# A change to a kernel

A Trainium2 kernel in raw Bass. Each change is traced through the code before it is run; then its result is given, and at the end why.

## The inputs

From the reference program:

~~~python
kernel_name = 'mk_recurrent_d1_jaxref_r8_6585af'
_drawn_inputs = setup_inputs
def setup_inputs(seed: int=0):
    np.random.seed(seed)
    _w = jnp.asarray
    def _L0_attn_setup():
        import jax, jax.numpy as jnp
        import numpy as np
        B, N, D_MODEL, H, D_HEAD = (1, 256, 128, 16, 64)
        A0, A1, LIM = (1.0, 1.0, 1.0)
        def _fastmax_causal_p1(q, k, v):
            qn = jnp.max(jnp.linalg.norm(q, axis=-1), axis=-1)[..., None, None]
            kn = jnp.max(jnp.linalg.norm(k, axis=-1), axis=-1)[..., None, None]
            q = LIM * q / qn
            k = LIM * k / kn
            n = q.shape[2]
            kv = jnp.cumsum(k[..., :, None] * v[..., None, :], axis=2)
            num = A0 * jnp.cumsum(v, axis=2) + A1 * jnp.einsum('bhnd,bhnde->bhne', q, kv)
            ksum = jnp.cumsum(k, axis=2)
            den = A0 * jnp.arange(1, n + 1, dtype=q.dtype) + A1 * jnp.einsum('bhnd,bhnd->bhn', q, ksum)
            return num / den[..., None]
        key = jax.random.key(seed)
        ks = jax.random.split(key, 6)
        s = 1.0 / np.sqrt(D_MODEL).astype(np.float32)
        return {'X': jax.random.normal(ks[0], (B, N, D_MODEL), jnp.float32), 'Wq': jax.random.normal(ks[1], (H * D_HEAD, D_MODEL), jnp.float32) * s, 'Wk': jax.random.normal(ks[2], (H * D_HEAD, D_MODEL), jnp.float32) * s, 'Wv': jax.random.normal(ks[3], (H * D_HEAD, D_MODEL), jnp.float32) * s, 'Wo': jax.random.normal(ks[4], (D_MODEL, H * D_HEAD), jnp.float32) * s, 'bo': jnp.zeros((D_MODEL,), jnp.float32)}
    _L0_attn_in = _L0_attn_setup()
    def _L0_ffn_setup():
        import jax, jax.numpy as jnp
        import numpy as np
        DIM = 128
        HIDDEN = 384
        SCALE = 1.0 / 127.0
        def _dequant(w_int, dtype):
            return w_int.astype(dtype) * jnp.asarray(SCALE, dtype)
        key = jax.random.key(seed)
        k_x, k_g, k_u, k_d = jax.random.split(key, 4)
        x = jax.random.normal(k_x, (4, 256, DIM), dtype=jnp.float32)
        w_gate = jax.random.randint(k_g, (HIDDEN, DIM), -127, 128, dtype=jnp.int32)
        w_up = jax.random.randint(k_u, (HIDDEN, DIM), -127, 128, dtype=jnp.int32)
        w_down = jax.random.randint(k_d, (DIM, HIDDEN), -127, 128, dtype=jnp.int32)
        return {'x': x, 'w_gate': w_gate, 'w_up': w_up, 'w_down': w_down}
    _L0_ffn_in = _L0_ffn_setup()
    _d = {'L0_attn_X': _L0_attn_in['X'], 'L0_attn_Wq': _L0_attn_in['Wq'], 'L0_attn_Wk': _L0_attn_in['Wk'], 'L0_attn_Wv': _L0_attn_in['Wv'], 'L0_attn_Wo': _L0_attn_in['Wo'], 'L0_attn_bo': _L0_attn_in['bo'], 'L0_ffn_w_gate': _L0_ffn_in['w_gate'], 'L0_ffn_w_up': _L0_ffn_in['w_up'], 'L0_ffn_w_down': _L0_ffn_in['w_down']}
    _x0 = _d['L0_attn_X']
    _d['L0_attn_X'] = jax.random.normal(jax.random.fold_in(jax.random.key(seed), 1), (16, 512, 128), dtype=_x0.dtype)
    del _x0
    return _d
def setup_inputs(seed=0):
    import zlib
    import numpy as np
    out = dict(_drawn_inputs(seed))
    spreads = {'L0_attn_bo': (0.0, 0.1)}
    factors = {}
    for name, (base, spread) in spreads.items():
        noise = np.random.default_rng([zlib.crc32(name.encode()), seed]).standard_normal(out[name].shape)
        drawn = base * np.exp(spread * noise) if base else spread * noise
        out[name] = jnp.asarray(drawn.astype(out[name].dtype))
    for name, factor in factors.items():
        out[name] = (out[name] * factor).astype(out[name].dtype)
    return out
~~~

## The kernel

This version passes the check below. Parts that the changes do not touch are left out, as marked.

~~~python
from contextlib import ExitStack
import concourse.bass as bass
from concourse import mybir
ALU = mybir.AluOpType
ACT = mybir.ActivationFunctionType
AX = mybir.AxisListType
F32 = mybir.dt.float32
F32R = mybir.dt.float32r
F16 = mybir.dt.float16
I32 = mybir.dt.int32
P = 128
DH = 64
VE = DH + 2
LN_EPS = 1e-5
DEQUANT = 1.0 / 127.0
V_LOG = 0
O_LOG = 8
Q_SCALE = 64.0
K_SCALE = 4.0
W_SCALE = Q_SCALE * K_SCALE
def build(nc, X, WqT, WkT, WvT, WoT, bo, WgT, WuT, WdT, out):
    NB, N, D = X.shape
    HD = WqT.shape[1]
    FF = WgT.shape[1]
    C = N // P
    NP = HD // P
    NF = FF // P
    NH = 2 * NP
    HH = HD // 2
# ... lines 30 to 32 left out
    with ExitStack() as ctx:
        def sb(name, shape, dt=F32):
            return ctx.enter_context(nc.sbuf_tensor(name, shape, dt))
        def pb(name):
            return ctx.enter_context(nc.psum_tensor(name, [P, 512], F32))
        def sem(name):
            return ctx.enter_context(nc.semaphore(name))
# ... lines 40 to 55 left out
        wo_p = [sb(f"wo_{x}", [P, NP, D], F16) for x in ("hi", "lo")]
# ... lines 57 to 119 left out
        k_sq = sb("k_sq", [P, N])
        q_hi = sb("q_hi", [P, 2, N], F16)
        q_lo = sb("q_lo", [P, 2, N], F16)
        k_hi = sb("k_hi", [P, N], F16)
        k_lo = sb("k_lo", [P, N], F16)
        k_tok = sb("k_tok", [P, 2, 3, P], F16)
        v_hi = sb("v_hi", [P, 2, C, NP, VE], F16)
        v_lo = sb("v_lo", [P, 2, C, NP, VE], F16)
        state_hi = sb("state_hi", [P, 3, VE], F16)
        state_lo = sb("state_lo", [P, 3, VE], F16)
        weights = sb("weights", [P, 2, C, P])
        w_hi = sb("w_hi", [P, 2, C, P], F16)
        w_lo = sb("w_lo", [P, 2, C, P], F16)
        norm_cols = sb("norm_cols", [P, 4])
        norm_sq = sb("norm_sq", [P, 2])
        norm_inv = sb("norm_inv", [P, 2])
        rden = sb("rden", [P, 2, C, 1])
        o = sb("o", [P, C, 2, DH])
        o_hi = sb("o_hi", [P, C, 2, DH], F16)
        o_lo = sb("o_lo", [P, C, 2, DH], F16)
        oT_hi = sb("oT_hi", [P, C, P], F16)
        oT_lo = sb("oT_lo", [P, C, P], F16)
        b_s = [pb("b_s0"), pb("b_s1")]
        b_q = pb("b_q")
        b_k = pb("b_k")
        b_n = pb("b_n")
        b_t = pb("b_t")
        b_x = pb("b_x")
        b_y = pb("b_y")
        def o_bank(h):
            return b_s[h][:, 0:C * VE].rearrange("p (c e) -> p c e", c=C)
        norms_ps_view = b_n[:, 0:N // 2]
        spread_ps = b_n[:, 256:260]
        norm_max_ps = b_n[:, 262:263]
# ... lines 154 to 205 left out
        xc_lo_ready = sem("xc_lo_ready")
# ... lines 207 to 226 left out
        state_ps = sem("state_ps")
        state_hi_ready = sem("state_hi_ready")
        state_lo_ready = sem("state_lo_ready")
        scores_ps = sem("scores_ps")
        weights_ready = sem("weights_ready")
        w_hi_ready = [sem("w_hi_ready0"), sem("w_hi_ready1")]
        w_lo_ready = [sem("w_lo_ready0"), sem("w_lo_ready1")]
        o_ps = sem("o_ps")
        rden_ready = sem("rden_ready")
        o_ready = sem("o_ready")
        o_hi_ready = sem("o_hi_ready")
        o_lo_ready = sem("o_lo_ready")
        oT_hi_in = sem("oT_hi_in")
        oT_lo_in = sem("oT_lo_in")
        y_part = sem("y_part")
        mixed_ready = sem("mixed_ready")
        gate_h_ps = sem("gate_h_ps")
        silu_h_ready = sem("silu_h_ready")
        up_ps = sem("up_ps")
        hidden_ready = sem("hidden_ready")
        hid_hi_ready = sem("hid_hi_ready")
        hid_lo_ready = sem("hid_lo_ready")
        ffn_ps = sem("ffn_ps")
        gate_ready = sem("gate_ready")
        final_ps = sem("final_ps")
        out_ready = sem("out_ready")
        halves = [slice(i * HH, (i + 1) * HH) for i in range(2)]
        TURNS = 2 * 16
        def some(count):
            return count > 0
        def batches(body):
            for b in range(NB):
                body(b, b == 0, b == NB - 1)
        block = ctx.enter_context(nc.Block())
        @block.sync
        def _(sp):
            def load_x(b):
                sp.dma_start(x_in[:, :, :], x_dram[b]).then_inc(x_loaded, 16)
            def load_residual(b):
                if some(b):
                    sp.wait_ge(out_ready, b)
                sp.dma_start(x_res[:, :, :], x_dram[b]).then_inc(res_loaded, 16)
            def store(b):
                sp.wait_ge(out_ready, b + 1)
                sp.dma_start(out_dram[b], out_sb[:, :, :]).then_inc(out_stored, 16)
            def turn_keys(n):
                if some(n):
                    sp.wait_ge(state_ps, n)
                sp.wait_ge(k_hi_ready, n + 1)
                sp.dma_start(k_tok[:, 0], k_hi[:, 0:3 * P], transpose=True).then_inc(k_tok_in, 16)
                sp.wait_ge(k_lo_ready, n + 1)
                sp.dma_start(k_tok[:, 1], k_lo[:, 0:3 * P], transpose=True).then_inc(k_tok_in, 16)
            def turn_outputs(u):
                if some(u):
                    sp.wait_ge(y_part, u)
                sp.wait_ge(o_hi_ready, u + 1)
                sp.dma_start(oT_hi[:, :, :], o_hi[:, :, :, :].rearrange("p c h e -> p (c h e)"), transpose=True)\
                    .then_inc(oT_hi_in, 16)
                sp.wait_ge(o_lo_ready, u + 1)
                sp.dma_start(oT_lo[:, :, :], o_lo[:, :, :, :].rearrange("p c h e -> p (c h e)"), transpose=True)\
                    .then_inc(oT_lo_in, 16)
            load_x(0)
            sp.dma_start(wv[:, :], WvT).then_inc(wv_in, 16)
            sp.dma_start(wq[:, :], WqT).then_inc(wq_in, 16)
            sp.dma_start(wk[:, :], WkT).then_inc(wk_in, 16)
            sp.dma_start(wg_i[:, :], WgT).then_inc(ffn_in, 16)
            sp.dma_start(wu_i[:, :], WuT).then_inc(ffn_in, 16)
            sp.dma_start(wd_i[:, :, :], WdT.rearrange("(t p) d -> p t d", p=P)).then_inc(ffn_in, 16)
            sp.dma_start(wo[:, :, :], WoT.rearrange("(t p) d -> p t d", p=P)).then_inc(wo_in, 16)
            sp.dma_start(bo_col[:, :], bo.rearrange("(p o) -> p o", o=1)).then_inc(wo_in, 16)
            sp.wait_ge(xn_ready, 1)
            load_x(1)
            load_residual(0)
            turn_keys(0)
            def body(b, first, last):
                for t in range(NP):
                    u = b * NP + t
                    if not (first and t == 0):
                        turn_outputs(u - 1)
                    if t == 2:
                        if not first:
                            store(b - 1)
                            load_residual(b)
                        if b + 2 < NB:
                            sp.wait_ge(xn_ready, b + 2)
                            load_x(b + 2)
                    if not (last and t == NP - 1):
                        turn_keys(u + 1)
            batches(body)
            turn_outputs(NB * NP - 1)
            store(NB - 1)
            sp.wait_ge(out_stored, 16 * NB)
        @block.gpsimd
        def _(pool):
# ... lines 321 to 333 left out
            def ln_rstd_of(b):
                pool.wait_ge(var_ready, b + 1)
                pool.tensor_tensor(ln_rstd[:, :], ln_var[:, :], minus_half[:, :], ALU.pow).then_inc(rstd_ready, 1)
            def invert_norms(n):
                pool.wait_ge(norm_sq_ready, n + 1)
                if some(n):
                    pool.wait_ge(k_lo_ready, n)
                pool.tensor_tensor(norm_inv[:, :], norm_sq[:, :], minus_half[:, 0:2], ALU.pow)\
                    .then_inc(norm_inv_ready, 1)
            def split_weights(u, h):
                pool.wait_ge(w_hi_ready[h], u + 1)
                if some(2 * u):
                    pool.wait_ge(o_ps, 2 * u)
                pool.tensor_tensor(w_lo[:, h], weights[:, h], w_hi[:, h], ALU.subtract).then_inc(w_lo_ready[h], 1)
            def outputs_lo(u):
                pool.wait_ge(o_hi_ready, u + 1)
                if some(u):
                    pool.wait_ge(oT_lo_in, 16 * u)
                pool.tensor_tensor(o_lo[:, :, :, :], o[:, :, :, :], o_hi[:, :, :, :], ALU.subtract)\
                    .then_inc(o_lo_ready, 1)
            def hidden_lo(b, f):
                pool.wait_ge(hid_hi_ready, b * NF + f + 1)
                pool.tensor_tensor(hid_lo[:, f, :], hidden[:, (b * NF + f) % 2], hid_hi[:, f, :].bitcast(F32),
                                   ALU.subtract).then_inc(hid_lo_ready, 1)
            pool.wait_ge(fill_ready, 2)
            ln_rstd_of(0)
            for h in range(2):
                pool.wait_ge(pool_const, 2 + h)
                pool.memset(head_sum[h * DH:(h + 1) * DH, h:h + 1], 1.0).then_inc(pool_const, 1)
            for g in range(4):
                quadrant = slice(32 * g, 32 * g + 32)
# ... lines 365 to 367 left out
                for h in range(2):
                    cols = head_rows[quadrant, h * DH:(h + 1) * DH]
                    pool.affine_select(out=cols, in_=cols, compare_op=ALU.not_equal, fill=1.0, base=-h,
                                       pattern=[[0, DH]], channel_multiplier=1).then_inc(pool_const, 1)
            pool.wait_ge(pool_const, 16)
            for c in range(3):
                pool.memset(before_chunk[:, c, c:3], 1.0).then_inc(pool_const, 1)
                pool.memset(before_chunk[:, c, 32 + c:32 + 3], 1.0).then_inc(pool_const, 1)
            pool.memset(ones_r[:, :].bitcast(F32), 1.0).then_inc(pool_const, 1)
            pool.memset(v_hi[:, :, :, :, DH:VE], 1.0).then_inc(v_filled, 1)
            pool.memset(v_lo[:, :, :, :, DH:VE], 0.0).then_inc(v_filled, 1)
            pool.memset(vs[:, :, :, :], 0.0).then_inc(rows_filled, 1)
            pool.memset(chunk_rows[:, :, :], 0.0).then_inc(rows_filled, 1)
# ... lines 381 to 398 left out
            for i, (lo, w, hi) in enumerate((
                    (wg_p[1][:, :], wg[:, :], wg_p[0][:, :]), (wu_p[1][:, :], wu[:, :], wu_p[0][:, :]),
                    (wd_p[1][:, :, :], wd[:, :, :], wd_p[0][:, :, :]))):
                pool.wait_ge(ffn_hi_ready, i + 1)
                pool.tensor_tensor(lo, w, hi.bitcast(F32), ALU.subtract).then_inc(ffn_lo_ready, 1)
            def body(b, first, last):
                for t in range(NP):
                    u = b * NP + t
# ... lines 407 to 418 left out
                    if first and t == 0:
                        pool.wait_ge(wo_hi_ready, 1)
                        pool.tensor_tensor(wo_p[1][:, :, :], wo_t[:, :, :], wo_p[0][:, :, :],
                                           ALU.subtract).then_inc(wo_lo_ready, 1)
            batches(body)
            outputs_lo(NB * NP - 1)
        CONSTS = 23
        @block.tensor
        def _(pe):
            def split_product(out_ps, stationary, moving, start=True, stop=True):
                (s_hi, s_lo), (m_hi, m_lo) = stationary, moving
                pe.matmul(out_ps, s_hi, m_hi, start=start, stop=False, skip_group_check=True)
                pe.matmul(out_ps, s_hi, m_lo, start=False, stop=False, skip_group_check=True)
                return pe.matmul(out_ps, s_lo, m_hi, start=False, stop=stop, skip_group_check=True)
            def tile(parts, t):
                return [w[:, t * P:(t + 1) * P] for w in parts]
            def x_of(b):
                return (x_hi[b % 2][:, :], x_lo[b % 2][:, :])
            def qk_weights(half):
                pe.wait_ge(wq_hi_ready, half)
                pe.wait_ge(wq_lo_ready, half)
                pe.wait_ge(wk_hi_ready, half)
                pe.wait_ge(wk_lo_ready, half)
            def v_weights(half):
                pe.wait_ge(wv_hi_ready, half)
                pe.wait_ge(wv_lo_ready, half)
            def ffn_weights(count):
                pe.wait_ge(ffn_hi_ready, count)
                pe.wait_ge(ffn_lo_ready, count)
            def project_qk(n):
                t = n % NP
                if some(n):
                    pe.wait_ge(q_lo_ready, n)
                split_product(b_q[:, :], tile(wq_p, t), x_of(n // NP)).then_inc(q_ps, 1)
                if some(n):
                    pe.wait_ge(k_lo_ready, n)
                split_product(b_k[:, :], tile(wk_p, t), x_of(n // NP)).then_inc(k_ps, 1)
            def values(b, half, c):
                split_product(b_x[:, :], tile((x_hi[b % 2], x_lo[b % 2]), c), [w[:, halves[half]] for w in wv_p])\
                    .then_inc(v_ps, 1)
            def norms(n):
                pe.wait_ge(q_sq_ready, n + 1)
                pe.wait_ge(k_sq_ready, n + 1)
                if some(n):
                    pe.wait_ge(norm_sq_ready, n)
                for g in range(4):
                    sq = (q_sq, k_sq)[g // 2]
                    mm = pe.matmul(norms_ps_view[32 * g:32 * g + 32], head_sum[:, :],
                                   sq[:, (g % 2) * (N // 2):(g % 2 + 1) * (N // 2)], start=True, stop=True)
                mm.then_inc(norms_ps, 1)
            def spread_norms(n):
                pe.wait_ge(norm_cols_ready, n + 1)
                pe.matmul(spread_ps, head_rows[:, :], norm_cols[:, :], start=True, stop=True)\
                    .then_inc(spread_done, 1)
# ... lines 473 to 485 left out
            def scores(u):
# ... lines 487 to 490 left out
                for c in range(C):
                    cols = slice(c * P, (c + 1) * P)
                    for p, (k_part, q_part) in enumerate(((k_hi, q_hi), (k_hi, q_lo), (k_lo, q_hi))):
                        for h in range(2):
                            rows = slice(h * DH, (h + 1) * DH)
                            mm = pe.matmul(b_s[h][:, cols], k_part[rows, cols], q_part[rows, u % 2, cols],
                                           start=(p == 0), stop=(p == 2), skip_group_check=True)
                            if c == C - 1 and p == 2:
                                mm.then_inc(scores_ps, 1)
            def sums_before(u):
                pe.wait_ge(weights_ready, 2 * u + 2)
                for c in range(1, C):
                    for h in range(2):
                        pe.matmul(o_bank(h)[:, c], chunk_pick[:, c - 1], vs[:, (u // NP) % 2, 2 * (u % NP) + h],
                                  start=(c == 1), stop=False, skip_group_check=True)
            def attend_before(u):
                pe.wait_ge(state_hi_ready, u + 1)
                pe.wait_ge(state_lo_ready, u + 1)
                for c in range(1, C):
                    cols = slice(c * P, (c + 1) * P)
                    for q_part, s_part in ((q_hi, state_hi), (q_hi, state_lo), (q_lo, state_hi)):
                        for h in range(2):
                            rows = slice(h * DH, (h + 1) * DH)
                            pe.matmul(o_bank(h)[:, c], q_part[rows, u % 2, cols], s_part[rows, c - 1],
                                      start=False, stop=False, skip_group_check=True)
            def attend_own(u, h, half, pair):
                pe.wait_ge(w_lo_ready[h], u + 1)
                for c in range(C):
                    for p, (w_part, v_part) in enumerate(((w_hi, v_hi), (w_hi, v_lo), (w_lo, v_hi))):
                        mm = pe.matmul(o_bank(h)[:, c], w_part[:, h, c], v_part[:, half, c, 2 * pair + h, :],
                                       start=False, stop=(c == C - 1 and p == 2), skip_group_check=True)
                mm.then_inc(o_ps, 1)
            def project_out(u, mixed_before):
                t = u % NP
                pe.wait_ge(oT_hi_in, 16 * (u + 1))
                pe.wait_ge(oT_lo_in, 16 * (u + 1))
                if t == 0 and some(mixed_before):
                    pe.wait_ge(mixed_ready, mixed_before)
                split_product(b_y[:, :], [w[:, t, :] for w in wo_p], (oT_hi[:, :, :], oT_lo[:, :, :]),
                              start=(t == 0), stop=(t == NP - 1)).then_inc(y_part, 1)
            def ffn_gate(b, f):
                split_product(b_n[:, :], tile(wg_p, f), x_of(b)).then_inc(gate_h_ps, 1)
            def ffn_up(b, f):
                split_product(b_n[:, :], tile(wu_p, f), x_of(b)).then_inc(up_ps, 1)
            def ffn_down(b):
                for f in range(NF):
                    pe.wait_ge(hid_hi_ready, b * NF + f + 1)
                    pe.wait_ge(hid_lo_ready, b * NF + f + 1)
                    mm = split_product(b_n[:, :], [w[:, f, :] for w in wd_p], (hid_hi[:, f, :], hid_lo[:, f, :]),
                                       start=(f == 0), stop=(f == NF - 1))
                mm.then_inc(ffn_ps, 1)
            def turn_xn(b, bank):
                pe.wait_ge(xn_ready, b + 1)
                for c in range(C):
                    mm = pe.transpose(bank[:, c * P:(c + 1) * P], xn[:, c, :], ident[:, :])
                mm.then_inc(xnT_ps, 1)
            def sum_xn(b):
                pe.wait_ge(xn_ready, b + 1)
                for c in range(3):
                    mm = pe.matmul(b_t[:, 0:2 * 32], xn[:, c, :], before_chunk[:, c, :],
                                   start=(c == 0), stop=(c == 2), skip_group_check=True)
                mm.then_inc(xc_ps, 1)
            def sum_values(b, half):
                pe.wait_ge(xc_hi_ready, b + 1)
                pe.wait_ge(xc_lo_ready, b + 1)
                split_product(b_t[0:2 * 32, :], (xc_hi[:, :], xc_lo[:, :]), [w[:, halves[half]] for w in wv_p])\
                    .then_inc(vs_ps, 1)
            def turn_mixed(b):
                pe.wait_ge(mixed_ready, b + 1)
                for c in range(C):
                    mm = pe.matmul(b_t[:, c * P:(c + 1) * P], mixed[:, c * P:(c + 1) * P], up_diag[:, :],
                                   start=True, stop=True, skip_group_check=True)
                mm.then_inc(final_ps, 1)
# ... lines 564 to 592 left out
            def scale_of_columns():
                pe.wait_ge(wo_sq_ready, 1)
                for t in range(NP):
                    mm = pe.matmul(b_y[:, 0:1], wo_sq[:, t, :], ones_col[:, :], start=(t == 0), stop=(t == NP - 1),
                                   skip_group_check=True)
                mm.then_inc(col_sq_ps, 1)
                pe.wait_ge(col_diag_ready, 1)
                pe.matmul(b_y[:, 0:P], ones_r[:, :], col_diag[:, :], start=True, stop=True).then_inc(col_ps, 1)
            def body(b, first, last):
                for t in range(NP):
# ... lines 603 to 606 left out
                    if more:
# ... lines 608 to 611 left out
                        project_qk(n)
                    if first and t == 0:
                        pe.wait_ge(wv_scaled, 2)
                    scores(u)
                    if t in (1, 3, 5):
                        pe.wait_ge(silu_h_ready, NF * b + (t + 1) // 2)
                    if t in (2, 4, 6):
                        pe.wait_ge(hidden_ready, NF * b + t // 2)
                    if t == 0 and not first:
                        pe.wait_ge(gate_ready, b)
                    if more:
                        norms(n)
                    if t < 5 or not last:
                        pe.wait_ge(v_lo_ready, NP * b + 4 + t)
                    if t < 4:
                        values(b, 1, t)
                    elif not last:
                        if t == 4:
                            pe.wait_ge(x_lo_ready, b + 2)
                        values(b + 1, 0, t - 4)
                    if more:
                        spread_norms(n)
                    if t == 2 and not first:
                        pe.wait_ge(out_ready, b)
                    if t == 3 and not last:
                        pe.wait_ge(xc_lo_ready, b + 2)
                    if t == 4 and not last:
                        pe.wait_ge(x_lo_ready, b + 2)
                    if t == 0 and first:
                        pe.wait_ge(vs_lo_ready, 2)
                    if t in (6, 7) and not last:
                        pe.wait_ge(vs_lo_ready, 2 * b + t - 3)
                    states(u, half, pair, NP * b + (4 if t < 4 else 8))
                    sums_before(u)
                    if more:
                        pe.wait_ge(norm_sq_ready, n + 1)
                    if first and t == 0:
                        ffn_weights(3)
                    if t in (0, 2, 4):
                        ffn_gate(b, t // 2)
                    if t in (1, 3, 5):
                        ffn_up(b, t // 2)
                    if t == 7:
                        ffn_down(b)
                    attend_before(u)
                    if t == 1 and not first:
                        turn_mixed(b - 1)
                    if t == 2 and not last:
                        sum_xn(b + 1)
                    if t == 3 and not last:
                        turn_xn(b + 1, b_t)
                    if t in (5, 6) and not last:
                        sum_values(b + 1, t - 5)
                    attend_own(u, 0, half, pair)
                    if first and t == 0:
                        scale_of_columns()
                    if first and t == 1:
                        pe.wait_ge(wo_hi_ready, 1)
                        pe.wait_ge(wo_lo_ready, 1)
                    if not (first and t == 0):
                        project_out(u - 1, b)
                    attend_own(u, 1, half, pair)
            batches(body)
            project_out(NB * NP - 1, NB - 1)
            turn_mixed(NB - 1)
        @block.scalar
        def _(act):
            def square_q(n):
                act.wait_ge(q_ps, n + 1)
                if some(n):
                    act.wait_ge(norms_ps, n)
                act.activation(q_sq[:, :], b_q[:, :], ACT.Square).then_inc(q_sq_ready, 1)
            def square_k(n):
                act.wait_ge(k_ps, n + 1)
                if some(n):
                    act.wait_ge(norms_ps, n)
                act.activation(k_sq[:, :], b_k[:, :], ACT.Square).then_inc(k_sq_ready, 1)
            def scale_q(n):
                act.wait_ge(norm_inv_ready, n + 1)
                if some(n - 1):
                    act.wait_ge(o_ps, 2 * (n - 1))
                act.activation(q_hi[:, n % 2], b_q[:, :], ACT.Copy, scale=norm_inv[:, 0:1]).then_inc(q_hi_ready, 1)
            def scale_k(n):
                if some(n):
                    act.wait_ge(scores_ps, 2 * n)
                    act.wait_ge(k_tok_in, TURNS * n)
                act.activation(k_hi[:, :], b_k[:, :], ACT.Copy, scale=norm_inv[:, 1:2]).then_inc(k_hi_ready, 1)
            def copy_values(half, c, count, o_count):
                act.wait_ge(v_ps, count)
                if some(o_count):
                    act.wait_ge(o_ps, o_count)
                act.activation(v_hi[:, half, c, :, 0:DH], b_x[:, :].rearrange("p (h e) -> p h e", e=DH), ACT.Copy)\
                    .then_inc(v_hi_ready, 1)
            def copy_weights(u, h):
                act.wait_ge(weights_ready, 2 * u + h + 1)
                if some(u):
                    act.wait_ge(o_ps, 2 * u)
                act.activation(w_hi[:, h], weights[:, h], ACT.Copy).then_inc(w_hi_ready[h], 1)
            def copy_state(u):
                act.wait_ge(state_ps, u + 1)
                if some(u):
                    act.wait_ge(o_ps, 2 * u)
                act.activation(state_hi[:, :, :], st_ps, ACT.Copy).then_inc(state_hi_ready, 1)
            def copy_outputs(u):
                act.wait_ge(o_ready, 2 * (u + 1))
                if some(u):
                    act.wait_ge(oT_hi_in, 16 * u)
                    act.wait_ge(o_lo_ready, u)
                act.activation(o_hi[:, :, :, :], o[:, :, :, :], ACT.Copy).then_inc(o_hi_ready, 1)
            def copy_xnT(b, bank):
                act.wait_ge(xnT_ps, b + 1)
                act.activation(x_hi[b % 2][:, :], bank[:, :], ACT.Copy).then_inc(x_hi_ready, 1)
            def copy_xc(b):
                act.wait_ge(xc_ps, b + 1)
                if some(2 * b):
                    act.wait_ge(vs_ps, 2 * b)
                act.activation(xc_hi[:, :], b_t[:, 0:2 * 32], ACT.Copy).then_inc(xc_hi_ready, 1)
            def copy_sums(b, half):
                act.wait_ge(vs_ps, 2 * b + half + 1)
                if some(b - 1):
                    act.wait_ge(o_ps, 16 * (b - 1))
                act.activation(vs[0:2 * 32, b % 2, half * NP:(half + 1) * NP, 0:DH],
                               b_t[0:2 * 32, :].rearrange("p (h e) -> p h e", e=DH), ACT.Copy).then_inc(vs_hi_ready, 1)
            def silu_hidden(b, f):
                act.wait_ge(gate_h_ps, b * NF + f + 1)
                if some(b * NF + f):
                    act.wait_ge(hidden_ready, b * NF + f)
                act.activation(silu_gate[:, :], b_n[:, :], ACT.Silu).then_inc(silu_h_ready, 1)
            def hidden_hi(b, f):
                act.wait_ge(hidden_ready, b * NF + f + 1)
                if some(b):
                    act.wait_ge(ffn_ps, b)
                act.activation(hid_hi[:, f, :], hidden[:, (b * NF + f) % 2], ACT.Copy).then_inc(hid_hi_ready, 1)
            act.wait_ge(wv_in, 16)
            act.activation(wv_sq[:, :], wv[:, :], ACT.Square).then_inc(wv_sq_ready, 1)
            act.wait_ge(wq_in, 16)
            act.activation(wq_p[0][:, halves[0]], wq[:, halves[0]], ACT.Copy).then_inc(wq_hi_ready, 1)
            copy_xnT(0, b_x)
            act.wait_ge(wk_in, 16)
            act.activation(wk_p[0][:, halves[0]], wk[:, halves[0]], ACT.Copy).then_inc(wk_hi_ready, 1)
            copy_xc(0)
            square_q(0)
            square_k(0)
            for i in range(2):
                act.wait_ge(wv_scaled, i + 1)
                act.activation(wv_p[0][:, halves[i]], wv_s[:, halves[i]], ACT.Copy).then_inc(wv_hi_ready, 1)
            scale_q(0)
            scale_k(0)
# ... lines 760 to 766 left out
            for i, (part, w) in enumerate(((wg_p[0][:, :], wg[:, :]), (wu_p[0][:, :], wu[:, :]),
                                           (wd_p[0][:, :, :], wd[:, :, :]))):
                act.wait_ge(ffn_scaled, i + 1)
                act.activation(part, w, ACT.Copy).then_inc(ffn_hi_ready, 1)
            act.wait_ge(wo_scaled, 1)
            act.activation(wo_sq[:, :, :], wo_s[:, :, :], ACT.Square).then_inc(wo_sq_ready, 1)
            def body(b, first, last):
                for t in range(NP):
                    u = b * NP + t
                    n = u + 1
                    more = not (last and t == NP - 1)
                    if more:
                        square_q(n)
                        square_k(n)
                    if not (first and t == 0):
                        copy_outputs(u - 1)
                    copy_weights(u, 0)
                    if t < 4:
                        copy_values(1, t, NP * b + 5 + t, 16 * b)
                    elif not last:
                        copy_values(0, t - 4, NP * b + 5 + t, 16 * b + 8)
                    copy_weights(u, 1)
                    copy_state(u)
                    if first and t == 0:
                        for part, w, ready in ((wq_p, wq, wq_hi_ready), (wk_p, wk, wk_hi_ready)):
                            act.activation(part[0][:, halves[1]], w[:, halves[1]], ACT.Copy).then_inc(ready, 1)
                        act.wait_ge(wo_t_ready, 1)
                        act.activation(wo_p[0][:, :, :], wo_t[:, :, :], ACT.Copy).then_inc(wo_hi_ready, 1)
                    if more:
                        scale_q(n)
                        scale_k(n)
                    if t == 2 and not last:
                        copy_xc(b + 1)
                    if t == 3 and not last:
                        copy_xnT(b + 1, b_t)
                    if t in (5, 6) and not last:
                        copy_sums(b + 1, t - 5)
                    if t in (2, 4, 6):
                        hidden_hi(b, t // 2 - 1)
                    if t in (0, 2, 4):
                        silu_hidden(b, t // 2)
                    if t == 7:
                        act.wait_ge(ffn_ps, b + 1)
                        if some(b):
                            act.wait_ge(mixed_ready, b)
                        act.activation(gate[:, :], b_n[:, :], ACT.Silu).then_inc(gate_ready, 1)
            batches(body)
            copy_outputs(NB * NP - 1)
        @block.vector
        def _(dve):
            def ln_statistics(b):
                dve.wait_ge(x_loaded, 16 * (b + 1))
                for c in range(C):
                    dve.bn_stats(ln_stats[:, c, :], x_in[:, c, :]).then_inc(stats_done, 1)
            def ln_moments(b):
                dve.wait_ge(stats_done, (b + 1) * C)
                dve.tensor_tensor(ln_gap[:, :], ln_stats[:, :, 1], ln_stats[:, :, 4], ALU.subtract)\
                    .then_inc(moment_step, 1)
                dve.tensor_tensor(ln_sum[:, :], ln_stats[:, :, 1], ln_stats[:, :, 4], ALU.add)\
                    .then_inc(moment_step, 1)
                dve.tensor_tensor(ln_dev[:, :], ln_stats[:, :, 2], ln_stats[:, :, 5], ALU.add)\
                    .then_inc(moment_step, 1)
                dve.wait_ge(moment_step, 5 * b + 3)
                dve.scalar_tensor_tensor(out=ln_gap2[:, :], in0=ln_gap[:, :], scalar=0.25, in1=ln_gap[:, :],
                                         op0=ALU.mult, op1=ALU.mult).then_inc(moment_step, 1)
                dve.tensor_scalar(ln_dev2[:, :], ln_dev[:, :], 1.0 / D, LN_EPS, ALU.mult, ALU.add)\
                    .then_inc(moment_step, 1)
                dve.tensor_scalar(ln_mean[:, :], ln_sum[:, :], 0.5, None, ALU.mult).then_inc(mean_ready, 1)
                dve.wait_ge(moment_step, 5 * b + 5)
                dve.tensor_tensor(ln_var[:, :], ln_dev2[:, :], ln_gap2[:, :], ALU.add).then_inc(var_ready, 1)
            def ln_apply(b):
                dve.wait_ge(rstd_ready, b + 1)
                dve.wait_ge(mean_ready, b + 1)
                if some(b):
                    dve.wait_ge(xnT_ps, b)
                    dve.wait_ge(xc_ps, b)
                for c in range(C):
                    last = dve.tensor_scalar(xn[:, c, :], x_in[:, c, :], ln_mean[:, c:c + 1], ln_rstd[:, c:c + 1],
                                             ALU.subtract, ALU.mult)
                last.then_inc(xn_ready, 1)
            def split_x(b, bank):
                dve.wait_ge(x_hi_ready, b + 1)
                dve.tensor_tensor(x_lo[b % 2][:, :], bank[:, :], x_hi[b % 2][:, :].bitcast(F32), ALU.subtract)\
                    .then_inc(x_lo_ready, 1)
            def split_xc(b):
                dve.wait_ge(xc_hi_ready, b + 1)
                dve.tensor_tensor(xc_lo[:, :], b_t[:, 0:2 * 32], xc_hi[:, :].bitcast(F32), ALU.subtract)\
                    .then_inc(xc_lo_ready, 1)
            def split_sums(b, half):
                dve.wait_ge(vs_hi_ready, 2 * b + half + 1)
                rows = vs[32:36, b % 2, half * NP:(half + 1) * NP, 0:DH]
                dve.tensor_tensor(rows, b_t[32:36, :].rearrange("p (h e) -> p h e", e=DH), rows, ALU.subtract)\
                    .then_inc(vs_lo_ready, 1)
            def split_values(half, c, count):
                dve.wait_ge(v_hi_ready, count)
                dve.tensor_tensor(v_lo[:, half, c, :, 0:DH], b_x[:, :].rearrange("p (h e) -> p h e", e=DH),
                                  v_hi[:, half, c, :, 0:DH], ALU.subtract).then_inc(v_lo_ready, 1)
            causal_all = causal[:, :].rearrange("p (o q) -> p o q", o=1).to_broadcast([P, C, P])
            def make_weights(u, h):
                dve.wait_ge(scores_ps, 2 * u + h + 1)
                if some(u):
                    dve.wait_ge(w_lo_ready[h], u)
                dve.scalar_tensor_tensor(out=weights[:, h], in0=b_s[h][:, :].rearrange("p (c q) -> p c q", c=C),
                                         scalar=W_SCALE, in1=causal_all, op0=ALU.add, op1=ALU.mult)\
                    .then_inc(weights_ready, 1)
            def normalise(u, h):
                dve.wait_ge(o_ps, 2 * u + h + 1)
                if h == 0 and some(u):
                    dve.wait_ge(o_lo_ready, u)
                dve.reciprocal(rden[:, h], o_bank(h)[:, :, DH:DH + 1]).then_inc(rden_ready, 1)
                dve.wait_ge(rden_ready, 2 * u + h + 1)
                dve.tensor_tensor(o[:, :, h], o_bank(h)[:, :, 0:DH], rden[:, h].to_broadcast([P, C, DH]), ALU.mult)\
                    .then_inc(o_ready, 1)
            def reduce_norms(n):
                dve.wait_ge(norms_ps, n + 1)
                dve.tensor_reduce(norm_max_ps, norms_ps_view, AX.X, ALU.max).then_inc(norm_max_ready, 1)
                dve.wait_ge(norm_max_ready, n + 1)
                dve.tensor_tensor(norm_cols[:, :], norm_max_ps.to_broadcast([P, 4]), norm_pick[:, :], ALU.mult)\
                    .then_inc(norm_cols_ready, 1)
            def norms_of_heads(n):
                dve.wait_ge(spread_done, n + 1)
                dve.tensor_reduce(norm_sq[:, :], spread_ps.rearrange("p (j s) -> p j s", s=2), AX.X, ALU.max)\
                    .then_inc(norm_sq_ready, 1)
            def split_q(n):
                dve.wait_ge(q_hi_ready, n + 1)
                dve.scalar_tensor_tensor(out=q_lo[:, n % 2], in0=b_q[:, :], scalar=norm_inv[:, 0:1], in1=q_hi[:, n % 2],
                                         op0=ALU.mult, op1=ALU.subtract).then_inc(q_lo_ready, 1)
            def split_k(n):
                dve.wait_ge(k_hi_ready, n + 1)
                dve.scalar_tensor_tensor(out=k_lo[:, :], in0=b_k[:, :], scalar=norm_inv[:, 1:2], in1=k_hi[:, :],
                                         op0=ALU.mult, op1=ALU.subtract).then_inc(k_lo_ready, 1)
            def split_state(u):
                dve.wait_ge(state_hi_ready, u + 1)
                dve.tensor_tensor(state_lo[:, :, :], st_ps, state_hi[:, :, :], ALU.subtract).then_inc(state_lo_ready, 1)
            def mix(b):
                dve.wait_ge(y_part, (b + 1) * NP)
                dve.wait_ge(gate_ready, b + 1)
                dve.wait_ge(out_scale_ready, 2)
                if some(b):
                    dve.wait_ge(final_ps, b)
                dve.scalar_tensor_tensor(out=mixed[:, :], in0=b_y[:, :], scalar=bo_t[:, :], in1=gate[:, :],
                                         op0=ALU.add, op1=ALU.mult).then_inc(mixed_ready, 1)
            def add_residual(b):
                dve.wait_ge(final_ps, b + 1)
                dve.wait_ge(res_loaded, 16 * (b + 1))
                if some(16 * b):
                    dve.wait_ge(out_stored, 16 * b)
                dve.tensor_tensor(out_sb[:, :, :].rearrange("p c d -> p (c d)"), b_t[:, :],
                                  x_res[:, :, :].rearrange("p c d -> p (c d)"), ALU.add).then_inc(out_ready, 1)
            def multiply_up(b, f):
                dve.wait_ge(up_ps, b * NF + f + 1)
                if some(b * NF + f - 1):
                    dve.wait_ge(hid_lo_ready, b * NF + f - 1)
                dve.tensor_tensor(hidden[:, (b * NF + f) % 2], b_n[:, :], silu_gate[:, :], ALU.mult)\
                    .then_inc(hidden_ready, 1)
            def lo_part(part, w, cols, hi_ready, lo_ready, count):
                dve.wait_ge(hi_ready, count)
                dve.tensor_tensor(part[1][:, cols], w[:, cols], part[0][:, cols].bitcast(F32), ALU.subtract)\
                    .then_inc(lo_ready, 1)
# ... lines 926 to 931 left out
            dve.wait_ge(row_sq_ps, 1)
            dve.tensor_copy(row_sq[:, :], b_y[:, 0:NP]).then_inc(scale_step, 1)
            dve.wait_ge(scale_step, 1)
            dve.tensor_scalar(exp_sq[:, :], row_sq[:, :].bitcast(I32), 23, None, ALU.logical_shift_right)\
# ... lines 936 to 981 left out
            def scale_wo():
                dve.wait_ge(col_sq_ps, 1)
                dve.tensor_copy(col_sq[:, :], b_y[:, 0:1]).then_inc(col_step, 1)
                dve.wait_ge(col_step, 1)
                dve.tensor_scalar(col_exp[:, :], col_sq[:, :].bitcast(I32), 23, None, ALU.logical_shift_right)\
# ... lines 987 to 1009 left out
                dve.tensor_tensor(wo_t[:, :, :], wo_s[:, :, :],
                                  b_y[:, 0:P].rearrange("p (o d) -> p o d", o=1).to_broadcast([P, NP, D]), ALU.mult)\
                    .then_inc(wo_t_ready, 1)
            def body(b, first, last):
                for t in range(NP):
                    u = b * NP + t
                    n = u + 1
                    more = not (last and t == NP - 1)
                    if not (first and t == 0):
                        normalise(u - 1, 0)
                        normalise(u - 1, 1)
                    if t in (2, 4, 6):
                        multiply_up(b, t // 2 - 1)
                    if t == 0 and first:
                        ln_statistics(1)
                        ln_moments(1)
                    if t == (1 if first else 0) and not last:
                        ln_apply(b + 1)
                    if t == 1 and not first:
                        mix(b - 1)
                    if t == 5 and b + 2 < NB:
                        ln_statistics(b + 2)
                        ln_moments(b + 2)
                    make_weights(u, 0)
                    if more:
                        reduce_norms(n)
                    make_weights(u, 1)
                    if more:
                        norms_of_heads(n)
                    if t < 4:
                        split_values(1, t, NP * b + 5 + t)
                    elif not last:
                        split_values(0, t - 4, NP * b + 5 + t)
                    split_state(u)
                    if first and t == 0:
                        scale_wo()
                    if first and t == 0:
                        lo_part(wq_p, wq, halves[1], wq_hi_ready, wq_lo_ready, 2)
                        lo_part(wk_p, wk, halves[1], wk_hi_ready, wk_lo_ready, 2)
                    if more:
                        split_q(n)
                        split_k(n)
                    if t == 1 and not first:
                        add_residual(b - 1)
                    if t == 2 and not last:
                        split_xc(b + 1)
                    if t == 3 and not last:
                        split_x(b + 1, b_t)
                    if t in (5, 6) and not last:
                        split_sums(b + 1, t - 5)
            batches(body)
            normalise(NB * NP - 1, 0)
            normalise(NB * NP - 1, 1)
            mix(NB - 1)
            add_residual(NB - 1)
def kernel(L0_attn_X, L0_attn_Wq, L0_attn_Wk, L0_attn_Wv, L0_attn_Wo, L0_attn_bo,
           L0_ffn_w_gate, L0_ffn_w_up, L0_ffn_w_down):
    import numpy as np
# ... lines 1068 to 1081 left out
    args = [nc.dram_tensor(n, v.shape, mybir.dt.from_np(v.dtype), kind="ExternalInput").ap()
            for n, v in arrays.items()]
    out = nc.dram_tensor("out", arrays["X"].shape, F32, kind="ExternalOutput").ap()
# ... lines 1085 to 1088 left out
~~~

## The check

Each version is built for the chip and then run in the instruction-level simulator with its race detector on. The run must end, and the outputs must be finite and agree with the reference within bounds. A version can fail by a data race, a semaphore race, a deadlock, NaN or inf, wrong values, a read of memory that it has not written, or a refusal by the build. The simulator fills memory that was never written with NaN and refuses most reads of bytes that still belong to an earlier tile. The race detector takes semaphore waits and drains, with what follows from them, as order. Queue order serves between TensorE's matmuls and transposes, except in the row-tile case below; on another engine it does not order a compute instruction's write after an earlier compute instruction's read, whatever the distance. It also counts as data races, when nothing orders them, two engines on one PSUM bank and 32-partition quadrant, reads included; two matmuls from different row tiles of one tiling mode into one bank and quadrant; and two Pool instructions in which different Q7 cores both read or both write the same 16 partitions, the cores being counted from each operand's start partition. A wait on an engine's compute instruction covers its earlier compute instructions. Most reads of SBUF or PSUM bytes last written under another tensor's name are refused, padding included.

## Change 1, to the kernel above

~~~diff
--- before.py
+++ after.py
@@ -135,10 +135,10 @@
         norm_inv = sb("norm_inv", [P, 2])
         rden = sb("rden", [P, 2, C, 1])
         o = sb("o", [P, C, 2, DH])
-        o_hi = sb("o_hi", [P, C, 2, DH], F16)
-        o_lo = sb("o_lo", [P, C, 2, DH], F16)
-        oT_hi = sb("oT_hi", [P, C, P], F16)
-        oT_lo = sb("oT_lo", [P, C, P], F16)
+        o_hi = sb("o_hi", [P, 2, C, 2, DH], F16)
+        o_lo = sb("o_lo", [P, 2, C, 2, DH], F16)
+        oT_hi = sb("oT_hi", [P, 2, C, P], F16)
+        oT_lo = sb("oT_lo", [P, 2, C, P], F16)
         b_s = [pb("b_s0"), pb("b_s1")]
         b_q = pb("b_q")
         b_k = pb("b_k")
@@ -236,8 +236,8 @@
         o_ready = sem("o_ready")
         o_hi_ready = sem("o_hi_ready")
         o_lo_ready = sem("o_lo_ready")
-        oT_hi_in = sem("oT_hi_in")
-        oT_lo_in = sem("oT_lo_in")
+        oT_hi_in = [sem("oT_hi_in0"), sem("oT_hi_in1")]
+        oT_lo_in = [sem("oT_lo_in0"), sem("oT_lo_in1")]
         y_part = sem("y_part")
         mixed_ready = sem("mixed_ready")
         gate_h_ps = sem("gate_h_ps")
@@ -277,14 +277,14 @@
                 sp.wait_ge(k_lo_ready, n + 1)
                 sp.dma_start(k_tok[:, 1], k_lo[:, 0:3 * P], transpose=True).then_inc(k_tok_in, 16)
             def turn_outputs(u):
-                if some(u):
-                    sp.wait_ge(y_part, u)
+                if some(u - 1):
+                    sp.wait_ge(y_part, u - 1)
                 sp.wait_ge(o_hi_ready, u + 1)
-                sp.dma_start(oT_hi[:, :, :], o_hi[:, :, :, :].rearrange("p c h e -> p (c h e)"), transpose=True)\
-                    .then_inc(oT_hi_in, 16)
+                sp.dma_start(oT_hi[:, u % 2], o_hi[:, u % 2].rearrange("p c h e -> p (c h e)"), transpose=True)\
+                    .then_inc(oT_hi_in[u % 2], 16)
                 sp.wait_ge(o_lo_ready, u + 1)
-                sp.dma_start(oT_lo[:, :, :], o_lo[:, :, :, :].rearrange("p c h e -> p (c h e)"), transpose=True)\
-                    .then_inc(oT_lo_in, 16)
+                sp.dma_start(oT_lo[:, u % 2], o_lo[:, u % 2].rearrange("p c h e -> p (c h e)"), transpose=True)\
+                    .then_inc(oT_lo_in[u % 2], 16)
             load_x(0)
             sp.dma_start(wv[:, :], WvT).then_inc(wv_in, 16)
             sp.dma_start(wq[:, :], WqT).then_inc(wq_in, 16)
@@ -303,7 +303,7 @@
                     u = b * NP + t
                     if not (first and t == 0):
                         turn_outputs(u - 1)
-                    if t == 2:
+                    if t == 3:
                         if not first:
                             store(b - 1)
                             load_residual(b)
@@ -347,9 +347,9 @@
                 pool.tensor_tensor(w_lo[:, h], weights[:, h], w_hi[:, h], ALU.subtract).then_inc(w_lo_ready[h], 1)
             def outputs_lo(u):
                 pool.wait_ge(o_hi_ready, u + 1)
-                if some(u):
-                    pool.wait_ge(oT_lo_in, 16 * u)
-                pool.tensor_tensor(o_lo[:, :, :, :], o[:, :, :, :], o_hi[:, :, :, :], ALU.subtract)\
+                if some(u - 1):
+                    pool.wait_ge(oT_lo_in[u % 2], 16 * (u // 2))
+                pool.tensor_tensor(o_lo[:, u % 2], o[:, :, :, :], o_hi[:, u % 2], ALU.subtract)\
                     .then_inc(o_lo_ready, 1)
             def hidden_lo(b, f):
                 pool.wait_ge(hid_hi_ready, b * NF + f + 1)
@@ -520,13 +520,14 @@
                         mm = pe.matmul(o_bank(h)[:, c], w_part[:, h, c], v_part[:, half, c, 2 * pair + h, :],
                                        start=False, stop=(c == C - 1 and p == 2), skip_group_check=True)
                 mm.then_inc(o_ps, 1)
-            def project_out(u, mixed_before):
+            def project_out(u):
                 t = u % NP
-                pe.wait_ge(oT_hi_in, 16 * (u + 1))
-                pe.wait_ge(oT_lo_in, 16 * (u + 1))
+                mixed_before = u // NP
+                pe.wait_ge(oT_hi_in[u % 2], 16 * (u // 2 + 1))
+                pe.wait_ge(oT_lo_in[u % 2], 16 * (u // 2 + 1))
                 if t == 0 and some(mixed_before):
                     pe.wait_ge(mixed_ready, mixed_before)
-                split_product(b_y[:, :], [w[:, t, :] for w in wo_p], (oT_hi[:, :, :], oT_lo[:, :, :]),
+                split_product(b_y[:, :], [w[:, t, :] for w in wo_p], (oT_hi[:, u % 2], oT_lo[:, u % 2]),
                               start=(t == 0), stop=(t == NP - 1)).then_inc(y_part, 1)
             def ffn_gate(b, f):
                 split_product(b_n[:, :], tile(wg_p, f), x_of(b)).then_inc(gate_h_ps, 1)
@@ -631,10 +632,10 @@
                         values(b + 1, 0, t - 4)
                     if more:
                         spread_norms(n)
-                    if t == 2 and not first:
+                    if t == 2 and not last:
+                        pe.wait_ge(xc_lo_ready, b + 2)
+                    if t == 3 and not first:
                         pe.wait_ge(out_ready, b)
-                    if t == 3 and not last:
-                        pe.wait_ge(xc_lo_ready, b + 2)
                     if t == 4 and not last:
                         pe.wait_ge(x_lo_ready, b + 2)
                     if t == 0 and first:
@@ -654,10 +655,10 @@
                     if t == 7:
                         ffn_down(b)
                     attend_before(u)
-                    if t == 1 and not first:
+                    if t == 1 and not last:
+                        sum_xn(b + 1)
+                    if t == 2 and not first:
                         turn_mixed(b - 1)
-                    if t == 2 and not last:
-                        sum_xn(b + 1)
                     if t == 3 and not last:
                         turn_xn(b + 1, b_t)
                     if t in (5, 6) and not last:
@@ -665,14 +666,15 @@
                     attend_own(u, 0, half, pair)
                     if first and t == 0:
                         scale_of_columns()
-                    if first and t == 1:
+                    if first and t == 2:
                         pe.wait_ge(wo_hi_ready, 1)
                         pe.wait_ge(wo_lo_ready, 1)
-                    if not (first and t == 0):
-                        project_out(u - 1, b)
+                    if not (first and t < 2):
+                        project_out(u - 2)
                     attend_own(u, 1, half, pair)
             batches(body)
-            project_out(NB * NP - 1, NB - 1)
+            project_out(NB * NP - 2)
+            project_out(NB * NP - 1)
             turn_mixed(NB - 1)
         @block.scalar
         def _(act):
@@ -714,10 +716,10 @@
                 act.activation(state_hi[:, :, :], st_ps, ACT.Copy).then_inc(state_hi_ready, 1)
             def copy_outputs(u):
                 act.wait_ge(o_ready, 2 * (u + 1))
-                if some(u):
-                    act.wait_ge(oT_hi_in, 16 * u)
-                    act.wait_ge(o_lo_ready, u)
-                act.activation(o_hi[:, :, :, :], o[:, :, :, :], ACT.Copy).then_inc(o_hi_ready, 1)
+                if some(u - 1):
+                    act.wait_ge(oT_hi_in[u % 2], 16 * (u // 2))
+                    act.wait_ge(o_lo_ready, u - 1)
+                act.activation(o_hi[:, u % 2], o[:, :, :, :], ACT.Copy).then_inc(o_hi_ready, 1)
             def copy_xnT(b, bank):
                 act.wait_ge(xnT_ps, b + 1)
                 act.activation(x_hi[b % 2][:, :], bank[:, :], ACT.Copy).then_inc(x_hi_ready, 1)
@@ -795,7 +797,7 @@
                     if more:
                         scale_q(n)
                         scale_k(n)
-                    if t == 2 and not last:
+                    if t == 1 and not last:
                         copy_xc(b + 1)
                     if t == 3 and not last:
                         copy_xnT(b + 1, b_t)
@@ -1025,7 +1027,7 @@
                         ln_moments(1)
                     if t == (1 if first else 0) and not last:
                         ln_apply(b + 1)
-                    if t == 1 and not first:
+                    if t == 2 and not first:
                         mix(b - 1)
                     if t == 5 and b + 2 < NB:
                         ln_statistics(b + 2)
@@ -1049,10 +1051,10 @@
                     if more:
                         split_q(n)
                         split_k(n)
-                    if t == 1 and not first:
+                    if t == 1 and not last:
+                        split_xc(b + 1)
+                    if t == 2 and not first:
                         add_residual(b - 1)
-                    if t == 2 and not last:
-                        split_xc(b + 1)
                     if t == 3 and not last:
                         split_x(b + 1, b_t)
                     if t in (5, 6) and not last:
~~~

### Trace

**Step 1. The diff, hunk by hunk.**
- `o_hi`, `o_lo`, `oT_hi`, `oT_lo` gain a leading dimension of 2. Each grows by 1024 bytes per partition, 4 KiB in all.
- `oT_hi_in`, `oT_lo_in` become two semaphores each.
- `turn_outputs` uses slot `u % 2` and waits `y_part >= u - 1`.
- SP: store, residual load and `load_x(b + 2)` move from t=2 to t=3.
- Pool `outputs_lo`: slot `u % 2`, wait `16 * (u // 2)`.
- PE `project_out(u)`: slotted operands, and `mixed_before = u // NP`.
- PE waits before `states`: `xc_lo_ready` moves to t=2 and `out_ready` to t=3.
- PE: `sum_xn` moves to t=1 and `turn_mixed` to t=2 (bank `b_t`).
- PE: `wo` waits move to t=2, `project_out(u - 2)` runs in turn u, and two calls remain in the tail (bank `b_y`).
- ACT `copy_outputs`: slotted, with waits two turns back. `copy_xc` moves to t=1.
- DVE: `mix` moves to t=2, `split_xc` to t=1, `add_residual` to t=2.

With the inputs: NB=16, C=4, NP=8, NF=3, turns u = 0..127.

**Step 2. Slot reuse of `o_hi`.** Writer: `act.activation(o_hi[:, u % 2], ...)`. Readers of the slot's old bytes are DMA(u-2) and Pool `outputs_lo(u-2)`.
- u=0 and u=1: `some(u - 1)` is false, and both slots are fresh.
- u=2: `oT_hi_in[0] >= 16` is DMA(0), and `o_lo_ready >= 1` is `outputs_lo(0)`.
- u=65: `oT_hi_in[1] >= 512`. Odd turns 1..63 are 32 DMAs, so 512 is exactly DMA(63). `o_lo_ready >= 64` is `outputs_lo(63)`.
- u=127: 16*63 = 1008, which is DMA(125).

Both readers are covered.

**Step 3. `o_lo` and the single `o`.** `outputs_lo(u)` waits `oT_lo_in[u % 2] >= 16 * (u // 2)`, again DMA(u-2). `o` stays single. Could DVE overwrite it early, now that ACT waits less? `normalise(u, 0)` keeps `dve.wait_ge(o_lo_ready, u)`, which is `outputs_lo(u-1)`, itself after `o_hi_ready >= u`. Both reads of `o` are finished. The same chain, through `o_ready`, orders the rewrite of `rden`.

**Step 4. `oT` slots and the semaphores.** DMA(u) overwrites what `project_out(u-2)` read. That matmul group raises `y_part` to u-1, the value SP waits for (u=2 waits 1, u=127 waits 126). Can two DMAs share one semaphore in flight? The Trainium skill's DMA page warns that two such DMAs can satisfy a wait early. Here `project_out(u-2)` waited `16 * ((u-2) // 2 + 1)` on both semaphores of that parity before raising `y_part`. DMA(u-2) has therefore reached its full count before DMA(u) issues, and turns u and u-1 use different semaphores. Every wait has one meaning.

**Step 5. Operand shapes.** `o_hi[:, u % 2]` is [128,4,2,64], contiguous within the partition and flattened to 512 fp16. The destination is [128,4,128], as before. Slot offset 1024 bytes keeps the 32-byte alignment that the skill's DMA page asks of a transpose. All transposes shown stay on SP. Pool's operands keep their earlier dimensions. The two extra semaphores are small against the 256 on the core, of which some are reserved; 4 KiB is small growth, and the full space sum cannot be formed from the printed lines.

**Step 6. `b_y` accumulation.** `project_out(v)` runs in turn v+2.
- Turn 0 and turn 1 run none. Turn 2 runs `project_out(0)` after `wo_hi_ready` and `wo_lo_ready`. `wo_hi_ready` follows `wo_t_ready`, so DVE's `scale_wo` read of `b_y` is done.
- Batch b: `project_out(8b-1)` runs in turn 8b+1 and makes `y_part` = 8b. `mix(b-1)`, at DVE t=2, waits `(b-1+1)*8` = 8b.
- `project_out(8b)` runs in turn 8b+2, has start=True and waits `mixed_ready >= b`.

Is that a cycle? `mix(b-1)` precedes `make_weights(8b+2, 0)` on DVE and needs turn 8b+1 of PE, plus `gate_ready >= b` from ACT's t=7 of the previous batch, older `final_ps` and `out_scale_ready >= 2` from DVE's own turn 0. `multiply_up(b, 0)` ahead of it needs `ffn_up` of t=1. No cycle forms.
- Tail: turn 127 runs 125, then 126 and 127 run, `y_part` = 128, and `mix(15)` waits 128.

**Step 7. `b_t` through one batch.** `st_ps` is defined in unseen lines and `states` is partly left out. The guards before `states` are consistent with its bank being `b_t`, and that is the strict case to test.
- t=1: `attend_before` waits `state_hi_ready` and `state_lo_ready`, so the state reads are finished; `sum_xn(b+1)` then writes. ACT `copy_xc` and DVE `split_xc` read at t=1, the second after `xc_hi_ready`.
- t=2: PE waits `xc_lo_ready >= b+2` before `states`. After `attend_before`, `turn_mixed(b-1)` writes, and `add_residual(b-1)` reads late in DVE t=2.
- t=3: PE waits `out_ready >= b` before `states`, then `turn_xn`.
- t=4: `x_lo_ready` as before.

Batch 0 skips the `out_ready` wait and has no `turn_mixed`. Batch 15 skips `sum_xn` and its wait, and keeps `turn_mixed(14)` with `out_ready >= 15`. Guards and writers match.

**Step 8. Is `xn` ready for the earlier `sum_xn`?** It waits `xn_ready >= b+2`.
- Batch 0: `ln_apply(1)` is at DVE t=1, before `make_weights(1, 0)`. PE reaches `sum_xn(1)` after `sums_before(1)`, which already needs those weights, so DVE has passed `ln_apply(1)`.
- Later batches: `ln_apply(b+1)` is at t=0.

Its overwrite of `xn` waits `xnT_ps` and `xc_ps` >= b+1, both from the previous batch. `copy_xc(b+1)` waits `vs_ps >= 2(b+1)`. `sum_values(b, .)` ran in batch b-1; for b=0, `vs_lo_ready >= 2` already held PE at t=0. The old `xc_hi` and `xc_lo` readers are done.

**Step 9. SP's later block.** At t=3, `store(b-1)` waits `out_ready >= b`, given by DVE at t=2. `add_residual(b-1)` needs `res_loaded >= 16b` (loaded in batch b-1 at t=3, or in the prologue) and `out_stored >= 16(b-1)`, also from batch b-1. `load_x(b+2)` at t=3 feeds `ln_statistics(b+2)` at t=5. `turn_keys` at t=3 queues behind the store's wait, which depends on nothing from SP's t=3.

**Step 10. What else leaned on the removed waits?**
- PE in turn u no longer learns that `normalise(u-1)` finished. Does `scores` rely on that? `scores(u)` came before `project_out(u-1)` in its turn even before the change, so that wait never protected it. Its own waits are left out and not changed.
- ACT loses `o_lo_ready >= u`. Its writes that Pool reads are `w_hi`, guarded by `o_ps >= 2u` after `w_lo_ready`, and `hid_hi`, guarded by `ffn_ps` after `hid_lo_ready`.
- ACT's `scale_k` keeps `k_tok_in`, and `scale_q` keeps `o_ps`.
- Pool's lines 407 to 418 are unseen. Its changed wait asks only for an older DMA, so it cannot add a cycle.

**Step 11. Weighing.** No fault was found. The riskiest new access is `turn_mixed(b-1)` writing `b_t` at t=2, with DVE reading it late in that turn. It is closed in front by `pe.wait_ge(xc_lo_ready, b + 2)` with the state waits, and behind by `pe.wait_ge(out_ready, b)` at t=3. The delayed start=True into `b_y` is closed by `mixed_ready >= u // NP`. The forecast is that the version passes; the remaining doubt lies in the unseen lines.

Verdict before the run: it passes the check (chance of passing: 92 in 100).

### Result

The version passed the check. It also gave the right result on a Trainium2 chip.

## Why change 1 passed

A near version failed with a semaphore race:

~~~text
SemaphoreRace: SP (I-1426) increments semaphore 186:oT_hi_in from 2032 to 2048 and is not ordered after PE (I-20629)'s wait for it >= 2032, which can be met by SP (I-1421) (incremented it to 2032) and also by this update: on hardware the wait may pass after either.
~~~

From that version to this one:

~~~diff
--- before.py
+++ after.py
@@ -237,6 +237,6 @@
         o_hi_ready = sem("o_hi_ready")
         o_lo_ready = sem("o_lo_ready")
-        oT_hi_in = sem("oT_hi_in")
-        oT_lo_in = sem("oT_lo_in")
+        oT_hi_in = [sem("oT_hi_in0"), sem("oT_hi_in1")]
+        oT_lo_in = [sem("oT_lo_in0"), sem("oT_lo_in1")]
         y_part = sem("y_part")
         mixed_ready = sem("mixed_ready")
@@ -282,8 +282,8 @@
                 sp.wait_ge(o_hi_ready, u + 1)
                 sp.dma_start(oT_hi[:, u % 2], o_hi[:, u % 2].rearrange("p c h e -> p (c h e)"), transpose=True)\
-                    .then_inc(oT_hi_in, 16)
+                    .then_inc(oT_hi_in[u % 2], 16)
                 sp.wait_ge(o_lo_ready, u + 1)
                 sp.dma_start(oT_lo[:, u % 2], o_lo[:, u % 2].rearrange("p c h e -> p (c h e)"), transpose=True)\
-                    .then_inc(oT_lo_in, 16)
+                    .then_inc(oT_lo_in[u % 2], 16)
             load_x(0)
             sp.dma_start(wv[:, :], WvT).then_inc(wv_in, 16)
@@ -349,5 +349,5 @@
                 pool.wait_ge(o_hi_ready, u + 1)
                 if some(u - 1):
-                    pool.wait_ge(oT_lo_in, 16 * (u - 1))
+                    pool.wait_ge(oT_lo_in[u % 2], 16 * (u // 2))
                 pool.tensor_tensor(o_lo[:, u % 2], o[:, :, :, :], o_hi[:, u % 2], ALU.subtract)\
                     .then_inc(o_lo_ready, 1)
@@ -524,6 +524,6 @@
                 t = u % NP
                 mixed_before = u // NP
-                pe.wait_ge(oT_hi_in, 16 * (u + 1))
-                pe.wait_ge(oT_lo_in, 16 * (u + 1))
+                pe.wait_ge(oT_hi_in[u % 2], 16 * (u // 2 + 1))
+                pe.wait_ge(oT_lo_in[u % 2], 16 * (u // 2 + 1))
                 if t == 0 and some(mixed_before):
                     pe.wait_ge(mixed_ready, mixed_before)
@@ -718,5 +718,5 @@
                 act.wait_ge(o_ready, 2 * (u + 1))
                 if some(u - 1):
-                    act.wait_ge(oT_hi_in, 16 * (u - 1))
+                    act.wait_ge(oT_hi_in[u % 2], 16 * (u // 2))
                     act.wait_ge(o_lo_ready, u - 1)
                 act.activation(o_hi[:, u % 2], o[:, :, :, :], ACT.Copy).then_inc(o_hi_ready, 1)
~~~

The easiest break was the meaning of the transpose waits. PE now runs `project_out(u - 2)` in turn u, and SP waits only for `y_part >= u - 1`, so transposes u and u+1 can be in flight together.

The near version counted both slots on one `oT_hi_in`. Its message fits `project_out(126)`: PE waits for 16*127 = 2032, DMA(126) brings the count there, and DMA(127) raises it to 2048. DMA(127) needed only `y_part >= 126`, while `project_out(126)` makes it 127, so nothing puts that increment after PE's wait. The rule comes from the message. The Trainium skill's DMA page gives the chip side: increments of a later DMA can fill the count before the earlier one has landed.

Here `.then_inc(oT_hi_in[u % 2], 16)` separates neighbours. The next increment on a parity is DMA(u+2), which waits for `y_part >= u + 1`, raised by `project_out(u)` after its waits. The waits in `copy_outputs(u)` and `outputs_lo(u)` ask for `16 * (u // 2)`; the next increment on that parity is DMA(u), issued only after `o_hi_ready` or `o_lo_ready` reaches u + 1. In the near version the message names only PE's wait.

The trace in hindsight. The forecast was right. Step 4 decided it: it found that same-parity DMAs are ordered through `y_part`. Its "Every wait has one meaning" is true, but it tested only PE's waits; those of ACT and Pool are closed by `o_hi_ready` and `o_lo_ready` reaching u + 1.

Step 10 is false in "Its writes that Pool reads are `w_hi`" and `hid_hi`: Pool also reads `o_hi`, as well as `wo_p[0]` and the FFN high parts. Step 2 had covered `o_hi`. Step 10 is also false in "PE in turn u no longer learns that `normalise(u-1)` finished": `sums_before(u)` still waits `weights_ready >= 2 * u + 2`, which `make_weights(u, 1)` raises after `normalise(u - 1, 0)` and `normalise(u - 1, 1)` on DVE. What PE loses is only the knowledge through `project_out`.

Steps 5, 7 and 10 leaned on left-out lines: the space total, the bank of `st_ps`, the waits in `scores`, and Pool's body. The simulator pass settles these for the checker, and the chip run gave the right result.

To carry over. When a DMA target is double-buffered and its consumer moves a turn later, check the order behind each wait: it is enough that the next increment of that semaphore is issued only after the wait has passed, or only after the increments that the wait counts have reached their full count; one counter over both slots can lose that order where one counter per slot can keep it.
